# A change to a kernel

A Trainium2 kernel in Tile for eight cores. Each change is traced through the code before it is run; then its result is given, and at the end why.

## The inputs

From the reference program:

~~~python
kernel_name = 'mk_macaron_d1_jaxref_r4_fb561a'
~~~

The reference program's inputs, by name, type and shape, before any split over the cores:

~~~text
L0_attn_x: bfloat16 [8, 1024, 256]
L0_attn_w_qkv: bfloat16 [768, 256]
L0_attn_w_proj: bfloat16 [256, 256]
L0_attn_b_proj: bfloat16 [256]
L0_ffn_gate_w: bfloat16 [16, 256]
L0_ffn_gate_b: bfloat16 [16]
L0_ffn_We1: bfloat16 [16, 256, 128]
L0_ffn_be1: bfloat16 [16, 128]
L0_ffn_We2: bfloat16 [16, 128, 256]
L0_ffn_be2: bfloat16 [16, 256]
L0_ffn_We3: bfloat16 [16, 256, 128]
L0_ffn_be3: bfloat16 [16, 128]
L0_ffn_ws1: bfloat16 [256, 256]
L0_ffn_bs1: bfloat16 [256]
L0_ffn_ws2: bfloat16 [256, 256]
L0_ffn_bs2: bfloat16 [256]
L0_ffn_ws3: bfloat16 [256, 256]
L0_ffn_bs3: bfloat16 [256]
~~~

## The kernel

This version passes the check below. Lines that stand in the diff are not repeated here, as marked.

~~~python
import concourse.bass as bass
import concourse.tile as tile
from concourse import mybir
from concourse.masks import make_identity
from concourse.kernels.custom_comms.mesh import tile_mesh_allgather_device
F32 = mybir.dt.float32
BF = mybir.dt.bfloat16
U32 = mybir.dt.uint32
I32 = mybir.dt.int32
ALU = mybir.AluOpType
ACTF = mybir.ActivationFunctionType
AX = mybir.AxisListType
P = 128
NT = 4
E = 16
C = 256
# ... lines 17 to 34 stand in the diff
        dr = ctx.enter_context(tc.tile_pool(name="dr", bufs=2, space=bass.MemoryType.DRAM))
        xv = x_in[0].rearrange("(p j) d -> p j d", j=8)
        xb = cst.tile([P, 8, C], BF, name="xb")
        for h in range(2):
            nc.sync.dma_start(out=xb[:, 4 * h : 4 * h + 4, :], in_=xv[:, 4 * h : 4 * h + 4, :])
        gw_r = cst.tile([E, C], BF, name="gw_r")
        nc.scalar.dma_start(out=gw_r[:], in_=ins["L0_ffn_gate_w"][:, :])
        b_r = cst.tile([36, P], BF, name="b_r")
        nc.scalar.dma_start(out=b_r[0:16, :], in_=ins["L0_ffn_be1"][:, :])
        nc.scalar.dma_start(out=b_r[16:32, :], in_=ins["L0_ffn_be3"][:, :])
        nc.scalar.dma_start(out=b_r[32:34, :], in_=ins["L0_ffn_bs1"][:].rearrange("(m p) -> m p", m=2))
        nc.scalar.dma_start(out=b_r[34:36, :], in_=ins["L0_ffn_bs3"][:].rearrange("(m p) -> m p", m=2))
        gb = cst.tile([P, E], BF, name="gb")
        nc.scalar.dma_start(out=gb[:], in_=ins["L0_ffn_gate_b"][:].rearrange("(o e) -> o e", o=1).to_broadcast([P, E]))
        be2r = cst.tile([64, C], BF, name="be2r")
        nc.scalar.dma_start(
            out=be2r[:],
            in_=ins["L0_ffn_be2"][:, :].rearrange("e (o d) -> e o d", o=1).to_broadcast([E, 4, C]),
        )
        bs2r = cst.tile([1, 2, C], BF, name="bs2r")
        nc.scalar.dma_start(out=bs2r[:], in_=ins["L0_ffn_bs2"][:].rearrange("(a o d) -> a o d", a=1, o=1).to_broadcast([1, 2, C]))
        bpr = cst.tile([1, 2, C], BF, name="bpr")
        nc.scalar.dma_start(out=bpr[:], in_=ins["L0_attn_b_proj"][:].rearrange("(a o d) -> a o d", a=1, o=1).to_broadcast([1, 2, C]))
        ws1 = cst.tile([P, 2, 256], BF, name="ws1")
        ws3 = cst.tile([P, 2, 256], BF, name="ws3")
        ws2 = cst.tile([P, 2, 256], BF, name="ws2")
# ... lines 61 to 114 stand in the diff
            for c in range(2):
                for half in range(2):
                    pw = ps_m.tile([P, 4, P], BF, tag="m", name="pw")
                    for k in range(3):
                        nc.tensor.transpose(pw[:, k, :], wq_r[:, 3 * half + k, c::2], ident[:])
                    nc.scalar.copy(wqT[:, c, half * 384 : (half + 1) * 384], pw[:, 0:3, :].rearrange("p a b -> p (a b)"))
                pw = ps_m.tile([P, 4, P], BF, tag="m", name="pw")
# ... lines 122 to 169 stand in the diff
                k = 0
                for t in (hT, lT):
                    for c in range(2):
                        nc.tensor.matmul(
# ... lines 174 to 187 stand in the diff
            nc.vector.tensor_reduce(su[:], ex[:], axis=AX.X, op=ALU.add)
            nc.vector.reciprocal(su[:], su[:])
            pr = T(sh, "pr")
            nc.vector.tensor_tensor(pr[:], ex[:], su[:].to_broadcast(sh), op=ALU.mult)
            sc = T(sh, "sc")
            nc.vector.tensor_tensor(
                sc[:], pr[:], gb[:].rearrange("p (o e) -> p o e", o=1).to_broadcast(sh), op=ALU.add
            )
# ... lines 196 to 205 stand in the diff
            nc.vector.tensor_tensor(gsf, m[:, :, 0], m[:, :, 1], op=ALU.add)
            nc.vector.tensor_tensor(g2[:], s[:, :, 0], s[:, :, 1], op=ALU.max)
            nc.vector.tensor_tensor(gsf, gsf, g2[:], op=ALU.max)
            sh4 = [P, NT, 4, 4]
            other = gs[:].rearrange("p j (o g) -> p j o g", o=1).to_broadcast(sh4)
            mine = gs[:].rearrange("p j (g o) -> p j g o", o=1).to_broadcast(sh4)
            gt = T(sh4, "gt")
            eq = T(sh4, "eq")
            nc.vector.tensor_tensor(gt[:], other, mine, op=ALU.is_gt)
            nc.vector.tensor_tensor(eq[:], other, mine, op=ALU.is_equal)
            nc.vector.tensor_tensor(
                eq[:], eq[:], ltm[:].rearrange("p (o a) b -> p o a b", o=1).to_broadcast(sh4), op=ALU.mult
            )
            nc.vector.tensor_tensor(gt[:], gt[:], eq[:], op=ALU.add)
            rk = T([P, NT, 4, 1], "rk")
            nc.vector.tensor_reduce(rk[:], gt[:], axis=AX.X, op=ALU.add)
            nc.vector.tensor_scalar(rk[:], rk[:], 1.5, -1e30, op0=ALU.is_gt, op1=ALU.mult)
            nc.vector.tensor_tensor(
                sc[:].rearrange("p j (g e) -> p j g e", g=4),
                sc[:].rearrange("p j (g e) -> p j g e", g=4),
                rk[:].to_broadcast(sh4),
                op=ALU.add,
            )
            v8 = T([P, NT, 8], "v8")
# ... lines 230 to 290 stand in the diff
                for j in range(NT):
                    nc.tensor.matmul(
                        py[:, j, :], lhsT=uc[:, j * P : (j + 1) * P], rhs=w2, start=False, stop=False, skip_group_check=True
                    )
            for j in range(NT):
                nc.tensor.matmul(
# ... lines 297 to 329 stand in the diff
                for k in range(2):
                    nc.tensor.matmul(pk[:], lhsT=nT[:, k, j * P : (j + 1) * P], rhs=wqT[:, k, 256:768], start=(k == 0), stop=(k == 1))
                kk = hp.tile([P, 256], BF, tag="kk", name="kk")
                vv = hp.tile([P, 2, 129], BF, tag="vv", name="vv")
                nc.scalar.activation(kk[:], pk[:, 0:256], ACTF.Relu)
                nc.vector.tensor_copy(vv[:, :, 0:128], pk[:, 256:512].rearrange("p (c d) -> p c d", c=2))
                nc.gpsimd.memset(vv[:, :, 128:129], 1.0)
                kv.append((kk, vv))
            for c in range(2):
                pcx = ps_m.tile([P, 129], F32, tag="m", name="pcx")
                for j in range(NT):
# ... lines 341 to 374 stand in the diff
                    skip_group_check=True,
                )
            for j in range(NT):
                for c in range(2):
                    nc.tensor.matmul(
                        pp[:, j, :],
                        lhsT=aT[:, c, j * P : (j + 1) * P],
                        rhs=wpT[:, c, :],
                        start=False,
# ... lines 384 to 406 stand in the diff
~~~

## The check

Each version is built for the chip and then run in the instruction-level simulator with its race detector on. The run must end, and the outputs must be finite and agree with the reference within bounds. A version can fail by a data race, a semaphore race, a deadlock, NaN or inf, wrong values, a read of memory that it has not written, or a refusal by the build. The simulator fills memory that was never written with NaN and refuses most reads of bytes that still belong to an earlier tile. Tile gives a tile its slot at its first write; tiles of one tag take their slots in the order in which the code first writes them, while other ready work may be reordered; a deadlock over slots is found when the kernel is built.

## Change 1, to the kernel above

~~~diff
--- before.py
+++ after.py
@@ -17,18 +17,21 @@
 HT = NT * P
 def input_shard_spec():
     return {"L0_attn_x": (("core_a", "core_b", "hbm"), None, None)}
-def bc(ap, shape):
-    return ap.to_broadcast(shape)
+NB = 32
+BS = 64
 def kernel(tc, ins, outs):
     nc = tc.nc
     out = outs[0]
     x_in = ins["L0_attn_x"]
     from contextlib import ExitStack
+    SYNC = mybir.DependencyInfo(mybir.DependencyClass.Sync, mybir.DependencyReason.DATA)
     with ExitStack() as ctx:
         cst = ctx.enter_context(tc.tile_pool(name="cst", bufs=1))
         wk = ctx.enter_context(tc.tile_pool(name="wk", bufs=2))
         sm = ctx.enter_context(tc.tile_pool(name="sm", bufs=2))
         hp = ctx.enter_context(tc.tile_pool(name="hp", bufs=4))
+        up = ctx.enter_context(tc.tile_pool(name="up", bufs=10))
+        wbp = ctx.enter_context(tc.tile_pool(name="wbp", bufs=16))
         ps_h = ctx.enter_context(tc.tile_pool(name="ps_h", bufs=2, space=bass.MemoryType.PSUM))
         ps_y = ctx.enter_context(tc.tile_pool(name="ps_y", bufs=1, space=bass.MemoryType.PSUM))
         ps_m = ctx.enter_context(tc.tile_pool(name="ps_m", bufs=2, space=bass.MemoryType.PSUM))
@@ -61,54 +64,67 @@
         nc.sync.dma_start(out=ws1[:], in_=ins["L0_ffn_ws1"][:, :].rearrange("(p c) i -> p c i", c=2))
         nc.sync.dma_start(out=ws3[:], in_=ins["L0_ffn_ws3"][:, :].rearrange("(p c) i -> p c i", c=2))
         nc.sync.dma_start(out=ws2[:], in_=ins["L0_ffn_ws2"][:, :].rearrange("(m p) d -> p m d", m=2))
-        we1, we3, we2 = [], [], []
+        WC = 772
+        wall = cst.tile([P, E, WC], BF, name="wall")
+        wq_r = cst.tile([P, 6, C], BF, name="wq_r")
+        wp_r = cst.tile([P, 2, C], BF, name="wp_r")
         G = 4
         for g in range(E // G):
-            a = cst.tile([P, G, 2, P], BF, name=f"we1_{g}")
-            b = cst.tile([P, G, 2, P], BF, name=f"we3_{g}")
-            c_ = cst.tile([P, G, C], BF, name=f"we2_{g}")
-            nc.sync.dma_start(out=a[:], in_=ins["L0_ffn_We1"][g * G : (g + 1) * G].rearrange("e (p c) i -> p e c i", c=2))
-            nc.sync.dma_start(out=b[:], in_=ins["L0_ffn_We3"][g * G : (g + 1) * G].rearrange("e (p c) i -> p e c i", c=2))
-            nc.sync.dma_start(out=c_[:], in_=ins["L0_ffn_We2"][g * G : (g + 1) * G].rearrange("e p d -> p e d"))
-            we1.append(a)
-            we3.append(b)
-            we2.append(c_)
-        wq_r = cst.tile([P, 6, C], BF, name="wq_r")
-        nc.gpsimd.dma_start(out=wq_r[:], in_=ins["L0_attn_w_qkv"][:, :].rearrange("(o p) c -> p o c", p=P))
-        wp_r = cst.tile([P, 2, C], BF, name="wp_r")
-        nc.gpsimd.dma_start(out=wp_r[:], in_=ins["L0_attn_w_proj"][:, :].rearrange("(o p) c -> p o c", p=P))
-        ident_f = cst.tile([P, P], F32, name="ident_f")
-        make_identity(nc, ident_f[:])
+            sl = slice(g * G, (g + 1) * G)
+            nc.sync.dma_start(
+                out=wall[:, sl, 0:256], in_=ins["L0_ffn_We1"][sl].rearrange("e (p c) i -> p e (c i)", c=2)
+            )
+            nc.sync.dma_start(
+                out=wall[:, sl, 256:512], in_=ins["L0_ffn_We3"][sl].rearrange("e (p c) i -> p e (c i)", c=2)
+            )
+            nc.sync.dma_start(out=wall[:, sl, 512:768], in_=ins["L0_ffn_We2"][sl].rearrange("e p d -> p e d"))
+            if g == 0:
+                nc.sync.dma_start(out=wq_r[:], in_=ins["L0_attn_w_qkv"][:, :].rearrange("(o p) c -> p o c", p=P))
+                nc.sync.dma_start(out=wp_r[:], in_=ins["L0_attn_w_proj"][:, :].rearrange("(o p) c -> p o c", p=P))
         ident = cst.tile([P, P], BF, name="ident")
-        nc.vector.tensor_copy(ident[:], ident_f[:])
+        make_identity(nc, ident[:])
+        ltm = cst.tile([P, 4, 4], F32, name="ltm")
+        nc.vector.memset(ltm[:], 0.0)
+        for g in range(1, 4):
+            nc.vector.memset(ltm[:, g, 0:g], 1.0)
+        iota16 = cst.tile([P, E], F32, name="iota16")
+        nc.gpsimd.iota(iota16[:], pattern=[[1, E]], base=0, channel_multiplier=0, allow_small_or_imprecise_dtypes=True)
+        iota32 = cst.tile([1, NB], F32, name="iota32")
+        nc.gpsimd.iota(iota32[:], pattern=[[1, NB]], base=0, channel_multiplier=0, allow_small_or_imprecise_dtypes=True)
+        ones = cst.tile([P, P], BF, name="ones")
+        nc.vector.memset(ones[:], 1.0)
+        ones16 = cst.tile([P, E], F32, name="ones16")
+        nc.vector.memset(ones16[:], 1.0)
+        sut = cst.tile([P, P], BF, name="sut")
+        nc.gpsimd.affine_select(
+            sut[:], ones[:], pattern=[[1, P]], compare_op=ALU.is_ge, fill=0.0, base=-1, channel_multiplier=-1
+        )
+        zt = cst.tile([P, 1024], BF, name="zt")
+        nc.vector.memset(zt[:], 0.0)
         mask4 = cst.tile([64, 4], F32, name="mask4")
         nc.vector.tensor_reduce(
-            mask4[:], ident_f[0:64, 0:64].rearrange("p (e j) -> p j e", j=4), axis=AX.X, op=ALU.add
+            mask4[:], ident[0:64, 0:64].rearrange("p (e j) -> p j e", j=4), axis=AX.X, op=ALU.add
         )
         be2m = cst.tile([64, 4, C], BF, name="be2m")
         for j in range(NT):
             nc.vector.tensor_scalar(be2m[:, j, :], be2r[:], mask4[:, j : j + 1], None, op0=ALU.mult)
-        ones = cst.tile([1, P], BF, name="ones")
-        nc.vector.memset(ones[:], 1.0)
-        iota16 = cst.tile([P, E], F32, name="iota16")
-        nc.gpsimd.iota(iota16[:], pattern=[[1, E]], base=0, channel_multiplier=0, allow_small_or_imprecise_dtypes=True)
-        ltm = cst.tile([P, 4, 4], F32, name="ltm")
-        nc.vector.memset(ltm[:], 0.0)
-        for g in range(1, 4):
-            nc.vector.memset(ltm[:, g, 0:g], 1.0)
         bm = cst.tile([P, 8, 16], F32, name="bm")
         nc.vector.tensor_reduce(
-            bm[:, :, 0:1], ident_f[:].rearrange("p (h e) -> p h e", e=16), axis=AX.X, op=ALU.add
+            bm[:, :, 0:1], ident[:].rearrange("p (h e) -> p h e", e=16), axis=AX.X, op=ALU.add
         )
         nc.vector.tensor_copy(bm[:, :, 1:16], bm[:, :, 0:1].to_broadcast([P, 8, 15]))
         gwT = cst.tile([P, 2, E], BF, name="gwT")
-        bT = cst.tile([P, 36], F32, name="bT")
+        bT = cst.tile([P, 4], F32, name="bT")
         pt = ps_m.tile([P, 4, P], BF, tag="m", name="pt")
         for c in range(2):
             nc.tensor.transpose(pt[:, 0, c * E : (c + 1) * E], gw_r[:, c::2], ident[0:E, 0:E])
         nc.tensor.transpose(pt[:, 1, 0:36], b_r[:], ident[0:36, 0:36])
         nc.vector.tensor_copy(gwT[:], pt[:, 0, 0 : 2 * E].rearrange("p (c e) -> p c e", c=2))
-        nc.vector.tensor_copy(bT[:], pt[:, 1, 0:36])
+        nc.vector.tensor_copy(bT[:], pt[:, 1, 32:36])
+        nc.vector.tensor_copy(
+            wall[:, :, 768:770], pt[:, 1, 0:32].rearrange("p (k e) -> p e k", k=2)
+        )
+        nc.vector.memset(wall[:, :, 770:772], 0.0)
         wqT = cst.tile([P, 2, 768], BF, name="wqT")
         wpT = cst.tile([P, 2, C], BF, name="wpT")
         def attn_weights():
@@ -122,48 +138,50 @@
                 for k in range(2):
                     nc.tensor.transpose(pw[:, k, :], wp_r[:, k, c * P : (c + 1) * P], ident[:])
                 nc.scalar.copy(wpT[:, c, :], pw[:, 0:2, :].rearrange("p a b -> p (a b)"))
-        def rsqrt(y, var):
+        def rsqrt(y, var, n):
             ve = sm.tile([P, NT], F32, tag="ve", name="ve")
             t = sm.tile([P, NT], F32, tag="tn", name="tn")
-            nc.vector.tensor_scalar(ve[:], var, 1e-5, None, op0=ALU.add)
-            nc.vector.tensor_single_scalar(t[:].bitcast(I32), ve[:].bitcast(I32), 1, op=ALU.logical_shift_right)
-            nc.vector.tensor_scalar(
-                y[:].bitcast(I32), t[:].bitcast(I32), -1.0, 1597463007.0, op0=ALU.mult, op1=ALU.add
-            )
+            ve, t = ve[:, 0:n], t[:, 0:n]
+            nc.vector.tensor_scalar(ve, var, 1e-5, None, op0=ALU.add)
+            nc.vector.tensor_single_scalar(t.bitcast(I32), ve.bitcast(I32), 1, op=ALU.logical_shift_right)
+            nc.vector.tensor_scalar(y.bitcast(I32), t.bitcast(I32), -1.0, 1597463174.0, op0=ALU.mult, op1=ALU.add)
             for _ in range(3):
-                nc.vector.scalar_tensor_tensor(t[:], y[:], -0.5, y[:], op0=ALU.mult, op1=ALU.mult)
-                nc.vector.tensor_tensor(t[:], t[:], ve[:], op=ALU.mult)
-                nc.vector.scalar_tensor_tensor(y[:], t[:], 1.5, y[:], op0=ALU.add, op1=ALU.mult)
-        def layernorm(src, want_lo):
+                nc.vector.scalar_tensor_tensor(t, y, -0.5, y, op0=ALU.mult, op1=ALU.mult)
+                nc.vector.tensor_tensor(t, t, ve, op=ALU.mult)
+                nc.vector.scalar_tensor_tensor(y, t, 1.5, y, op0=ALU.add, op1=ALU.mult)
+        def layernorm(src, n, want_lo):
             st = sm.tile([P, NT, 6], F32, tag="st", name="st")
             mv = sm.tile([P, NT, 2], F32, tag="mv", name="mv")
             rs = sm.tile([P, NT], F32, tag="rs", name="rs")
             hi = wk.tile([P, NT, C], BF, tag="hi", name="hi")
             xf = wk.tile([P, NT, C], F32, tag="xf", name="xf") if want_lo else None
             lo = wk.tile([P, NT, C], BF, tag="lo", name="lo") if want_lo else None
-            for j in range(NT):
+            for j in range(n):
                 nc.vector.bn_stats(st[:, j, :], src[:, j, :])
                 nc.vector.bn_aggr(mv[:, j, :], st[:, j, :])
-            rsqrt(rs, mv[:, :, 1])
-            for j in range(NT):
+            rsqrt(rs[:, 0:n], mv[:, 0:n, 1], n)
+            for j in range(n):
                 dst = xf if want_lo else hi
                 nc.vector.tensor_scalar(
                     dst[:, j, :], src[:, j, :], mv[:, j, 0:1], rs[:, j : j + 1], op0=ALU.subtract, op1=ALU.mult
                 )
                 if want_lo:
                     nc.scalar.copy(hi[:, j, :], xf[:, j, :])
-                    nc.gpsimd.tensor_tensor(lo[:, j, :], xf[:, j, :], hi[:, j, :], op=ALU.subtract)
+                    nc.vector.tensor_tensor(lo[:, j, :], xf[:, j, :], hi[:, j, :], op=ALU.subtract)
             def tr(t, tag):
                 tT = wk.tile([P, 2, HT], BF, tag=tag, name=tag)
                 for c in range(2):
                     pp = ps_m.tile([P, NT, P], BF, tag="m", name="pp")
-                    for j in range(NT):
+                    for j in range(n):
                         nc.tensor.transpose(pp[:, j, :], t[:, j, c::2], ident[:])
-                    nc.scalar.copy(tT[:, c, :], pp[:].rearrange("p a b -> p (a b)"))
+                    nc.scalar.copy(tT[:, c, 0 : n * P], pp[:, 0:n, :].rearrange("p a b -> p (a b)"))
                 return tT
             hT = tr(hi, "hT")
             lT = tr(lo, "lT") if want_lo else None
-            return hT, lT
+            return hi, hT, lT
+        def T(shape, name, dt=F32):
+            return sm.tile(shape, dt, tag=name, name=name)
+        sh = [P, NT, E]
         def gate(hT, lT):
             pg = ps_m.tile([P, NT, E], F32, tag="m", name="pg")
             for j in range(NT):
@@ -174,14 +192,10 @@
                             pg[:, j, :], lhsT=t[:, c, j * P : (j + 1) * P], rhs=gwT[:, c, :], start=(k == 0), stop=(k == 3)
                         )
                         k += 1
-            sh = [P, NT, E]
-            def T(shape, name, dt=F32):
-                return sm.tile(shape, dt, tag=name, name=name)
+            mx = T([P, NT, 1], "mx")
+            nc.vector.tensor_reduce(mx[:], pg[:], axis=AX.X, op=ALU.max)
             lg = T(sh, "lg")
-            nc.vector.tensor_copy(lg[:], pg[:])
-            mx = T([P, NT, 1], "mx")
-            nc.vector.tensor_reduce(mx[:], lg[:], axis=AX.X, op=ALU.max)
-            nc.vector.tensor_tensor(lg[:], lg[:], mx[:].to_broadcast(sh), op=ALU.subtract)
+            nc.vector.tensor_tensor(lg[:], pg[:], mx[:].to_broadcast(sh), op=ALU.subtract)
             ex = T(sh, "ex")
             nc.scalar.activation(ex[:], lg[:], ACTF.Exp)
             su = T([P, NT, 1], "su")
@@ -196,10 +210,8 @@
             v = sc[:].rearrange("p j (q two) -> p (j q) two", two=2)
             m = T([P, NT * 4, 2], "m2")
             s = T([P, NT * 4, 2], "s2")
-            mf = m[:].rearrange("p a b -> p (a b)")
-            sf = s[:].rearrange("p a b -> p (a b)")
-            nc.vector.tensor_tensor(mf, v[:, :, 0], v[:, :, 1], op=ALU.max)
-            nc.vector.tensor_tensor(sf, v[:, :, 0], v[:, :, 1], op=ALU.add)
+            nc.vector.tensor_tensor(m[:].rearrange("p a b -> p (a b)"), v[:, :, 0], v[:, :, 1], op=ALU.max)
+            nc.vector.tensor_tensor(s[:].rearrange("p a b -> p (a b)"), v[:, :, 0], v[:, :, 1], op=ALU.add)
             gs = T([P, NT, 4], "gs")
             g2 = T([P, NT * 4], "g2")
             gsf = gs[:].rearrange("p a b -> p (a b)")
@@ -230,61 +242,232 @@
             i8 = T([P, NT, 8], "i8", U32)
             for j in range(NT):
                 nc.vector.max_with_indices(v8[:, j, :], i8[:, j, :], sc[:, j, :])
-            idf = T([P, NT, 2], "idf")
-            nc.vector.tensor_copy(idf[:], i8[:, :, 0:2])
-            io = iota16[:].rearrange("p (o e) -> p o e", o=1).to_broadcast(sh)
-            o1 = T(sh, "o1")
-            o2 = T(sh, "o2")
-            nc.vector.tensor_tensor(o1[:], io, idf[:, :, 0:1].to_broadcast(sh), op=ALU.is_equal)
-            nc.vector.tensor_tensor(o2[:], io, idf[:, :, 1:2].to_broadcast(sh), op=ALU.is_equal)
-            nc.vector.tensor_tensor(o1[:], o1[:], o2[:], op=ALU.add)
+            idf = T([P, 2, NT, 1], "idf")
+            nc.vector.tensor_copy(idf[:], i8[:, :, 0:2].rearrange("p j (k o) -> p k j o", o=1))
+            oh = T([P, 2, NT, E], "oh")
+            io = iota16[:].rearrange("p (o e) -> p o e", o=1).to_broadcast([P, 2 * NT, E])
+            nc.vector.tensor_tensor(
+                oh[:].rearrange("p k j e -> p (k j) e"),
+                io,
+                idf[:].rearrange("p k j o -> p (k j) o").to_broadcast([P, 2 * NT, E]),
+                op=ALU.is_equal,
+            )
+            M = T(sh, "M", BF)
+            nc.vector.tensor_tensor(M[:], oh[:, 0, :, :], oh[:, 1, :, :], op=ALU.add)
+            return pr, oh, M
+        def combine_T(pr, M):
             cm = T([P, E, NT], "cm", BF)
-            nc.vector.tensor_tensor(cm[:].rearrange("p e j -> p j e"), o1[:], pr[:], op=ALU.mult)
+            nc.vector.tensor_tensor(cm[:].rearrange("p e j -> p j e"), M[:], pr[:], op=ALU.mult)
             pc = ps_m.tile([64, P], BF, tag="m", name="pc")
             nc.tensor.transpose(pc[:], cm[:].rearrange("p e j -> p (e j)"), ident[:])
             cT = T([64, P], "cT", BF)
             nc.vector.tensor_copy(cT[:], pc[:])
+            return cT
+        def combine_bcast(cT):
             cd = dr.tile([64, P], BF, tag="cd", name="cd")
-            nc.gpsimd.dma_start(out=cd[:], in_=cT[:])
+            nc.sync.dma_start(out=cd[:], in_=cT[:])
             cb = wk.tile([P, E, HT], BF, tag="cb", name="cb")
             cdf = cd[:].rearrange("a b -> (a b)").rearrange("(o f) -> o f", o=1)
             for g in range(4):
-                nc.gpsimd.dma_start(
+                nc.sync.dma_start(
                     out=cb[:, 4 * g : 4 * g + 4, :].rearrange("p e t -> p (e t)"),
                     in_=cdf[:, g * 4 * HT : (g + 1) * 4 * HT].to_broadcast([P, 4 * HT]),
                 )
-            return cT, cb
-        def experts(hT, cT, cb):
+            return cb
+        def zero_fill(f):
+            xs = dr.tile([NB * BS, C], BF, tag=f"xs{f}", name=f"xs{f}", bufs=1)
+            z = nc.scalar.dma_start(
+                out=xs[:].rearrange("(p a) d -> p (a d)", p=P).rearrange("p (a f) -> p a f", f=1024),
+                in_=zt[:].rearrange("p (o f) -> p o f", o=1).to_broadcast([P, NB * BS * C // P // 1024, 1024]),
+            )
+            return xs, z
+        def route(pr, oh, M, hi, xs, z, f):
+            pA = ps_m.tile([P, 80], F32, tag="m", name="pA")
+            nc.tensor.matmul(
+                pA[:, 0:64], lhsT=sut[:], rhs=M[:].rearrange("p j e -> p (j e)"), start=True, stop=False, skip_group_check=True
+            )
+            for j in range(NT - 1):
+                n = NT - 1 - j
+                nc.tensor.matmul(
+                    pA[:, (j + 1) * E : 64],
+                    lhsT=ones[:],
+                    rhs=M[:, j : j + 1, :].to_broadcast([P, n, E]),
+                    start=False,
+                    stop=False,
+                    skip_group_check=True,
+                )
+            for j in range(NT):
+                nc.tensor.matmul(
+                    pA[:, 64:80], lhsT=ones[:], rhs=M[:, j, :], start=False, stop=(j == NT - 1), skip_group_check=True
+                )
+            nbi = T([P, E], "nbi", I32)
+            nb = T([P, E], "nb", I32)
+            nc.vector.tensor_scalar(nbi[:], pA[:, 64:80], float(BS - 1), None, op0=ALU.add)
+            nc.vector.tensor_single_scalar(nb[:], nbi[:], 6, op=ALU.logical_shift_right)
+            incl = T([P, E], "incl")
+            nc.vector.tensor_tensor_scan(incl[:], ones16[:], nb[:], 0.0, op0=ALU.mult, op1=ALU.add)
+            exc = T([P, 1, E], "exc")
+            nc.vector.tensor_tensor(exc[:, 0, :], incl[:], nb[:], op=ALU.subtract)
+            slot = T([P, 1, NT, E], "slot")
+            nc.vector.scalar_tensor_tensor(
+                slot[:, 0, :, :],
+                exc[:].to_broadcast(sh),
+                float(BS),
+                pA[:, 0:64].rearrange("p (j e) -> p j e", e=E),
+                op0=ALU.mult,
+                op1=ALU.add,
+            )
+            prod = T([P, 2, NT, E], "prod")
+            nc.vector.tensor_tensor(prod[:], oh[:], slot[:].to_broadcast([P, 2, NT, E]), op=ALU.mult)
+            idx = T([P, 2 * NT], "idx", U32)
+            nc.vector.tensor_reduce(idx[:], prod[:].rearrange("p k j e -> p (k j) e"), axis=AX.X, op=ALU.add)
+            cmp = T([1, NB, E], "cmp")
+            nc.vector.tensor_tensor(
+                cmp[:],
+                incl[0:1, :].rearrange("p (o e) -> p o e", o=1).to_broadcast([1, NB, E]),
+                iota32[:].rearrange("p (b o) -> p b o", o=1).to_broadcast([1, NB, E]),
+                op=ALU.is_le,
+            )
+            ebf = T([1, NB], "ebf")
+            nc.vector.tensor_reduce(ebf[:], cmp[:], axis=AX.X, op=ALU.add)
+            eb = T([1, NB], "eb", I32)
+            nc.vector.tensor_scalar(eb[:], ebf[:], float(E - 1), None, op0=ALU.min)
+            cwp = T([P, 2, NT, E], "cwp")
+            nc.vector.tensor_tensor(
+                cwp[:], oh[:], pr[:].rearrange("p (o j) e -> p o j e", o=1).to_broadcast([P, 2, NT, E]), op=ALU.mult
+            )
+            cw = T([P, 2 * NT], "cw")
+            nc.vector.tensor_reduce(cw[:], cwp[:].rearrange("p k j e -> p (k j) e"), axis=AX.X, op=ALU.add)
+            nc.vector.tensor_scalar(cw[:], cw[:], 0.5, None, op0=ALU.mult)
+            scat = []
+            for k in range(2):
+                for j in range(NT):
+                    i = nc.gpsimd.indirect_dma_start(
+                        out=xs[:],
+                        out_offset=bass.IndirectOffsetOnAxis(ap=idx[:, k * NT + j : k * NT + j + 1], axis=0),
+                        in_=hi[:, j, :],
+                        in_offset=None,
+                    )
+                    if scat:
+                        tc.declare_no_dep(i.ins, group=f"sc{f}", reason="rows of distinct slots")
+                        tc.add_manual_dep(i.ins, z.ins.name, SYNC, reason="after the zero fill")
+                    tc.add_to_no_dep_group(f"sc{f}", i.ins)
+                    scat.append(i)
+            return idx, eb, cw, scat
+        def sparse_blocks(xs, eb, scat, f):
+            xg = cst.tile([P, NB // 2, C], BF, name=f"xg{f}")
+            xsv = xs[:].rearrange("(g p) d -> p g d", p=P)
+            for q in range(4):
+                ld = nc.sync.dma_start(out=xg[:, 4 * q : 4 * q + 4, :], in_=xsv[:, 4 * q : 4 * q + 4, :])
+                for i in scat:
+                    tc.add_manual_dep(ld.ins, i.ins.name, SYNC, reason="all rows scattered")
+            ys = dr.tile([NB * BS, C], BF, tag=f"ys{f}", name=f"ys{f}", bufs=1)
+            ysv = ys[:].rearrange("(g p) d -> p g d", p=P)
+            for q in range(4):
+                _, es = nc.values_load_multi_w_load_instructions(
+                    eb[0:1, 8 * q : 8 * q + 8],
+                    engines=(mybir.EngineType.SP,),
+                    min_val=0,
+                    max_val=E - 1,
+                    skip_runtime_bounds_check_because="clamped to the expert count",
+                )
+                wbs = []
+                for b in range(8):
+                    wb = wbp.tile([P, WC], BF, tag="wb", name="wb")
+                    nc.sync.dma_start(out=wb[:], in_=wall[:, bass.ds(es[b], 1), :].rearrange("p a b -> p (a b)"))
+                    wbs.append(wb)
+                xgT = wk.tile([P, 2, HT], BF, tag="xgT", name="xgT")
+                for c in range(2):
+                    pp = ps_m.tile([P, NT, P], BF, tag="m", name="pp")
+                    for g in range(4):
+                        nc.tensor.transpose(pp[:, g, :], xg[:, 4 * q + g, c::2], ident[:])
+                    if c == 0:
+                        nc.scalar.copy(xgT[:, c, :], pp[:].rearrange("p a b -> p (a b)"))
+                    else:
+                        nc.vector.tensor_copy(xgT[:, c, :], pp[:].rearrange("p a b -> p (a b)"))
+                p1 = ps_h.tile([P, HT], F32, tag="h1", name="p1")
+                p3 = ps_h.tile([P, HT], F32, tag="h3", name="p3")
+                s = hp.tile([P, HT], BF, tag="s", name="s")
+                u = hp.tile([P, HT], BF, tag="us", name="us")
+                for b in range(8):
+                    cl = slice(b * BS, (b + 1) * BS)
+                    wb = wbs[b]
+                    for c in range(2):
+                        nc.tensor.matmul(
+                            p1[:, cl], lhsT=wb[:, c * P : (c + 1) * P], rhs=xgT[:, c, cl], start=(c == 0), stop=(c == 1)
+                        )
+                    for c in range(2):
+                        nc.tensor.matmul(
+                            p3[:, cl],
+                            lhsT=wb[:, 256 + c * P : 256 + (c + 1) * P],
+                            rhs=xgT[:, c, cl],
+                            start=(c == 0),
+                            stop=(c == 1),
+                        )
+                    nc.scalar.activation(s[:, cl], p1[:, cl], ACTF.Silu, bias=wb[:, 768:769])
+                    nc.vector.scalar_tensor_tensor(
+                        u[:, cl], p3[:, cl], wb[:, 769:770], s[:, cl], op0=ALU.add, op1=ALU.mult
+                    )
+                for k in range(2):
+                    pyb = ps_m.tile([P, 2, C], F32, tag="m", name="pyb")
+                    for b in range(4 * k, 4 * k + 4):
+                        po = (b % 2) * BS
+                        nc.tensor.matmul(
+                            pyb[po : po + BS, (b // 2) % 2, :],
+                            lhsT=u[:, b * BS : (b + 1) * BS],
+                            rhs=wbs[b][:, 512:768],
+                            start=True,
+                            stop=True,
+                        )
+                    yb = hp.tile([P, 2, C], BF, tag="yb", name="yb")
+                    if k == 0:
+                        nc.scalar.copy(yb[:], pyb[:])
+                    else:
+                        nc.vector.tensor_copy(yb[:], pyb[:])
+                    g0 = 4 * q + 2 * k
+                    nc.sync.dma_start(out=ysv[:, g0 : g0 + 2, :], in_=yb[:])
+            return ys
+        def gather(ys, idx, f):
+            yg = cst.tile([P, 2, NT, C], BF, name=f"yg{f}")
+            for j in range(NT):
+                for k in range(2):
+                    nc.gpsimd.indirect_dma_start(
+                        out=yg[:, k, j, :],
+                        out_offset=None,
+                        in_=ys[:],
+                        in_offset=bass.IndirectOffsetOnAxis(ap=idx[:, k * NT + j : k * NT + j + 1], axis=0),
+                    )
+            return yg
+        def ffn(hT, cT, cb, todo):
             py = ps_y.tile([P, NT, C], F32, tag="y", name="py")
             for b in range(2):
                 nc.tensor.matmul(
                     py[:, 2 * b : 2 * b + 2, :].rearrange("p a d -> p (a d)"),
-                    lhsT=ones[:],
+                    lhsT=ones[0:1, :],
                     rhs=bs2r[:].rearrange("o a d -> o (a d)"),
                     start=True,
                     stop=False,
                     skip_group_check=True,
                 )
-            todo = [("s", 0), ("s", 1)] + [("e", e) for e in range(E)]
-            for n, (kind, e) in enumerate(todo):
+            for kind, e in todo:
                 p1 = ps_h.tile([P, HT], F32, tag="h1", name="p1")
                 p3 = ps_h.tile([P, HT], F32, tag="h3", name="p3")
                 for c in range(2):
-                    w = we1[e // 4][:, e % 4, c, :] if kind == "e" else ws1[:, c, e * P : (e + 1) * P]
+                    w = wall[:, e, c * P : (c + 1) * P] if kind == "e" else ws1[:, c, e * P : (e + 1) * P]
                     nc.tensor.matmul(p1[:], lhsT=w, rhs=hT[:, c, :], start=(c == 0), stop=(c == 1))
                 for c in range(2):
-                    w = we3[e // 4][:, e % 4, c, :] if kind == "e" else ws3[:, c, e * P : (e + 1) * P]
+                    w = wall[:, e, 256 + c * P : 256 + (c + 1) * P] if kind == "e" else ws3[:, c, e * P : (e + 1) * P]
                     nc.tensor.matmul(p3[:], lhsT=w, rhs=hT[:, c, :], start=(c == 0), stop=(c == 1))
-                col = e if kind == "e" else 32 + e
-                col3 = 16 + e if kind == "e" else 34 + e
+                b1 = wall[:, e, 768:769] if kind == "e" else bT[:, e : e + 1]
+                b3 = wall[:, e, 769:770] if kind == "e" else bT[:, 2 + e : 3 + e]
                 s = hp.tile([P, HT], BF, tag="s", name="s")
-                nc.scalar.activation(s[:], p1[:], ACTF.Silu, bias=bT[:, col : col + 1])
-                u = hp.tile([P, HT], BF, tag="u", name="u")
-                nc.vector.scalar_tensor_tensor(u[:], p3[:], bT[:, col3 : col3 + 1], s[:], op0=ALU.add, op1=ALU.mult)
+                nc.scalar.activation(s[:], p1[:], ACTF.Silu, bias=b1)
+                u = up.tile([P, HT], BF, tag="u", name="u")
+                nc.vector.scalar_tensor_tensor(u[:], p3[:], b3, s[:], op0=ALU.add, op1=ALU.mult)
                 if kind == "e":
                     uc = hp.tile([P, HT], BF, tag="uc", name="uc")
                     nc.vector.tensor_tensor(uc[:], u[:], cb[:, e, :], op=ALU.mult)
-                    w2 = we2[e // 4][:, e % 4, :]
+                    w2 = wall[:, e, 512:768]
                 else:
                     uc = u
                     w2 = ws2[:, e, :]
@@ -297,33 +480,61 @@
                     py[:, j, :], lhsT=cT[:], rhs=be2m[:, j, :], start=False, stop=True, skip_group_check=True
                 )
             return py
-        st1 = []
-        for h in range(2):
-            hT, lT = layernorm(xb[:, 4 * h : 4 * h + 4, :], True)
-            cT, cb = gate(hT, lT)
-            st1.append((hT, cT, cb))
-        attn_weights()
+        SHARED = [("s", 0), ("s", 1)]
+        ROUTED = [("e", e) for e in range(E)]
+        def flat(ap):
+            return ap.rearrange("p a d -> p (a d)")
+        def macaron_ffn(f, srcS, srcD, dstS, dstD, after_D, after_S):
+            xs, z = zero_fill(f)
+            hiS, hTS, lTS = layernorm(srcS, NT, True)
+            hiD, hTD, lTD = layernorm(srcD, NT, True)
+            prS, ohS, MS = gate(hTS, lTS)
+            idx, eb, cw, scat = route(prS, ohS, MS, hiS, xs, z, f)
+            cTS = combine_T(prS, MS)
+            prD, ohD, MD = gate(hTD, lTD)
+            cTD = combine_T(prD, MD)
+            cbD = combine_bcast(cTD)
+            ys = sparse_blocks(xs, eb, scat, f)
+            yg = gather(ys, idx, f)
+            if f == 0:
+                attn_weights()
+            py = ffn(hTD, cTD, cbD, SHARED + ROUTED)
+            for b in range(2):
+                nc.vector.scalar_tensor_tensor(
+                    flat(dstD[:, 2 * b : 2 * b + 2, :]),
+                    flat(py[:, 2 * b : 2 * b + 2, :]),
+                    0.5,
+                    flat(srcD[:, 2 * b : 2 * b + 2, :]),
+                    op0=ALU.mult,
+                    op1=ALU.add,
+                )
+            after_D()
+            py = ffn(hTS, cTS, None, SHARED)
+            part = wk.tile([P, NT, C], F32, tag="xf", name="part")
+            for b in range(2):
+                nc.vector.scalar_tensor_tensor(
+                    flat(part[:, 2 * b : 2 * b + 2, :]),
+                    flat(py[:, 2 * b : 2 * b + 2, :]),
+                    0.5,
+                    flat(srcS[:, 2 * b : 2 * b + 2, :]),
+                    op0=ALU.mult,
+                    op1=ALU.add,
+                )
+            for j in range(NT):
+                nc.vector.scalar_tensor_tensor(
+                    part[:, j, :], yg[:, 0, j, :], cw[:, j : j + 1], part[:, j, :], op0=ALU.mult, op1=ALU.add
+                )
+                nc.vector.scalar_tensor_tensor(
+                    dstS[:, j, :], yg[:, 1, j, :], cw[:, NT + j : NT + j + 1], part[:, j, :], op0=ALU.mult, op1=ALU.add
+                )
+            after_S()
         x2 = [cst.tile([P, NT, C], F32, name=f"x2_{h}") for h in range(2)]
         x3 = [cst.tile([P, NT, C], F32, name=f"x3_{h}") for h in range(2)]
         ctxs = cst.tile([P, 2, 129], F32, name="ctxs")
         qT = [cst.tile([P, 2, HT], BF, name=f"qT_{h}") for h in range(2)]
-        for h in range(2):
-            py = experts(*st1[h])
-            for b in range(2):
-                nc.vector.scalar_tensor_tensor(
-                    x2[h][:, 2 * b : 2 * b + 2, :].rearrange("p a d -> p (a d)"),
-                    py[:, 2 * b : 2 * b + 2, :].rearrange("p a d -> p (a d)"),
-                    0.5,
-                    xb[:, 4 * h + 2 * b : 4 * h + 2 * b + 2, :].rearrange("p a d -> p (a d)"),
-                    op0=ALU.mult,
-                    op1=ALU.add,
-                )
-            nT, _ = layernorm(x2[h][:], False)
-            for c in range(2):
-                pq = ps_m.tile([P, HT], F32, tag="m", name="pq")
-                for k in range(2):
-                    nc.tensor.matmul(pq[:], lhsT=wqT[:, k, c * P : (c + 1) * P], rhs=nT[:, k, :], start=(k == 0), stop=(k == 1))
-                nc.scalar.activation(qT[h][:, c, :], pq[:], ACTF.Relu)
+        first_kv = []
+        def kv_ctx(h):
+            _, nT, _ = layernorm(x2[h][:], NT, False)
             kv = []
             for j in range(NT):
                 pk = ps_m.tile([P, 512], F32, tag="m", name="pk")
@@ -341,34 +552,63 @@
                     nc.tensor.matmul(
                         pcx[:], lhsT=kv[j][0][:, c * P : (c + 1) * P], rhs=kv[j][1][:, c, :], start=(j == 0), stop=(j == NT - 1)
                     )
-                if h == 0:
+                if not first_kv:
                     nc.vector.tensor_copy(ctxs[:, c, :], pcx[:])
                 else:
                     nc.vector.tensor_tensor(ctxs[:, c, :], ctxs[:, c, :], pcx[:], op=ALU.add)
+            first_kv.append(h)
+            for c in range(2):
+                pq = ps_h.tile([P, HT], F32, tag="h1", name="pq")
+                for k in range(2):
+                    nc.tensor.matmul(pq[:], lhsT=wqT[:, k, c * P : (c + 1) * P], rhs=nT[:, k, :], start=(k == 0), stop=(k == 1))
+                nc.scalar.activation(qT[h][:, c, :], pq[:], ACTF.Relu)
+        macaron_ffn(
+            0, xb[:, 0:4, :], xb[:, 4:8, :], x2[0][:], x2[1][:], lambda: kv_ctx(1), lambda: kv_ctx(0)
+        )
         cx = cst.tile([P, 2, P], BF, name="cx")
-        kx = cst.tile([P, 2, P], BF, name="kx")
+        kx = cst.tile([P, 2, 8], BF, name="kx")
         bmf = bm[:].rearrange("p a b -> p (a b)")
         for c in range(2):
             nc.vector.tensor_tensor(cx[:, c, :], ctxs[:, c, 0:128], bmf, op=ALU.mult)
-            nc.vector.tensor_scalar(kx[:, c, :], bmf, ctxs[:, c, 128:129], None, op0=ALU.mult)
+            nc.vector.tensor_scalar(kx[:, c, :], bm[:, :, 0], ctxs[:, c, 128:129], None, op0=ALU.mult)
         eps = 1.1920928955078125e-07
-        st2 = []
-        for h in range(2):
+        for h in (1, 0):
+            pz = ps_m.tile([P, NT, 16], F32, tag="m", name="pz")
+            for j in range(NT):
+                for c in range(2):
+                    nc.tensor.matmul(
+                        pz[:, j, c * 8 : c * 8 + 8], lhsT=qT[h][:, c, j * P : (j + 1) * P], rhs=kx[:, c, :], start=True, stop=True
+                    )
+            z = T([P, NT, 16, 1], "z")
+            zf = z[:].rearrange("p a b o -> p (a b o)")
+            nc.vector.tensor_scalar(zf, pz[:].rearrange("p a b -> p (a b)"), eps, None, op0=ALU.add)
+            nc.vector.reciprocal(zf, zf)
+            at = wk.tile([P, NT, C], BF, tag="at", name="at")
+            for b in range(2):
+                po = ps_h.tile([P, 2, C], F32, tag="h1", name="po")
+                for i in range(2):
+                    j = 2 * b + i
+                    for c in range(2):
+                        nc.tensor.matmul(
+                            po[:, i, c * P : (c + 1) * P], lhsT=qT[h][:, c, j * P : (j + 1) * P], rhs=cx[:, c, :], start=True, stop=True
+                        )
+                nc.vector.tensor_tensor(
+                    at[:, 2 * b : 2 * b + 2, :].rearrange("p a (g d) -> p (a g) d", d=16),
+                    po[:].rearrange("p a (g d) -> p (a g) d", d=16),
+                    z[:, 2 * b : 2 * b + 2, :, :].rearrange("p a g o -> p (a g) o").to_broadcast([P, 32, 16]),
+                    op=ALU.mult,
+                )
             aT = wk.tile([P, 2, HT], BF, tag="aT", name="aT")
             for c in range(2):
-                po = ps_h.tile([P, HT], F32, tag="h1", name="po")
-                pd = ps_h.tile([P, HT], F32, tag="h3", name="pd")
-                nc.tensor.matmul(po[:], lhsT=cx[:, c, :], rhs=qT[h][:, c, :], start=True, stop=True)
-                nc.tensor.matmul(pd[:], lhsT=kx[:, c, :], rhs=qT[h][:, c, :], start=True, stop=True)
-                z = wk.tile([P, HT], F32, tag="z", name="z")
-                nc.vector.tensor_scalar(z[:], pd[:], eps, None, op0=ALU.add)
-                nc.vector.reciprocal(z[:], z[:])
-                nc.vector.tensor_tensor(aT[:, c, :], po[:], z[:], op=ALU.mult)
+                pa = ps_m.tile([P, NT, P], BF, tag="m", name="pa")
+                for j in range(NT):
+                    nc.tensor.transpose(pa[:, j, :], at[:, j, c * P : (c + 1) * P], ident[:])
+                nc.scalar.copy(aT[:, c, :], pa[:].rearrange("p a b -> p (a b)"))
             pp = ps_y.tile([P, NT, C], F32, tag="y", name="pp")
             for b in range(2):
                 nc.tensor.matmul(
-                    pp[:, 2 * b : 2 * b + 2, :].rearrange("p a d -> p (a d)"),
-                    lhsT=ones[:],
+                    flat(pp[:, 2 * b : 2 * b + 2, :]),
+                    lhsT=ones[0:1, :],
                     rhs=bpr[:].rearrange("o a d -> o (a d)"),
                     start=True,
                     stop=False,
@@ -384,23 +624,14 @@
                         stop=(c == 1),
                         skip_group_check=True,
                     )
-            nc.vector.tensor_tensor(x3[h][:], x2[h][:], pp[:], op=ALU.add)
-            hT, lT = layernorm(x3[h][:], True)
-            cT, cb = gate(hT, lT)
-            st2.append((hT, cT, cb))
+            for b in range(2):
+                nc.vector.tensor_tensor(
+                    flat(x3[h][:, 2 * b : 2 * b + 2, :]), flat(x2[h][:, 2 * b : 2 * b + 2, :]), flat(pp[:, 2 * b : 2 * b + 2, :]), op=ALU.add
+                )
         ov = out.rearrange("r (p j) d -> p r j d", j=8)
-        for h in range(2):
-            py = experts(*st2[h])
-            xo = wk.tile([P, NT * C], BF, tag="xo", name="xo")
-            for b in range(2):
-                nc.vector.scalar_tensor_tensor(
-                    xo[:, 512 * b : 512 * b + 512],
-                    py[:, 2 * b : 2 * b + 2, :].rearrange("p a d -> p (a d)"),
-                    0.5,
-                    x3[h][:, 2 * b : 2 * b + 2, :].rearrange("p a d -> p (a d)"),
-                    op0=ALU.mult,
-                    op1=ALU.add,
-                )
+        xo = [wk.tile([P, NT, C], BF, tag="xo", name="xo") for h in range(2)]
+        def send(h):
             every = cst.tile([P, 8, NT * C], BF, name=f"every{h}")
-            tile_mesh_allgather_device(tc, every[:], xo[:], "R p f -> S p R f", replica_groups=[list(range(8))])
+            tile_mesh_allgather_device(tc, every[:], flat(xo[h][:]), "R p f -> S p R f", replica_groups=[list(range(8))])
             nc.sync.dma_start(out=ov[:, :, 4 * h : 4 * h + 4, :], in_=every[:].rearrange("p r (j d) -> p r j d", j=4))
+        macaron_ffn(1, x3[1][:], x3[0][:], xo[1][:], xo[0][:], lambda: send(0), lambda: send(1))
~~~

### Trace

1. The hunks in order.
 - Helpers: `bc` goes; NB=32, BS=64, `SYNC`, pools `up` (10) and `wbp` (16).
 - Weights: one `wall` [128,16,772] BF; `wq_r`, `wp_r` move to the SP queue.
 - Constants: `ident` built in BF directly; `ltm`, `iota32`, `ones` [P,P], `ones16`, `sut`, `zt`; `bT` shrinks to 4 columns, the expert biases go into `wall[:, :, 768:770]`.
 - `rsqrt`/`layernorm` gain n; the magic constant changes; `lo` moves to VectorE.
 - `gate` reads `pg` in PSUM and returns `pr, oh, M`.
 - New: `zero_fill`, `route`, `sparse_blocks`, `gather`, `ffn`, `macaron_ffn`.
 - Attention: normalisation in token layout; `kx` is [P,2,8].
 - Output: `xo` both allocated first, `send(h)`.

2. Block count. Half S has 512 tokens with 2 experts each, so 1024 rows. Blocks = sum of ceil(n_e/64), at most floor(1024/64 + 16·63/64) = floor(31.75) = 31 ≤ 32. Slots fit in 32·64 = 2048 rows of `xs`. No row is out of bounds.

3. Slot arithmetic. `sut[p,i]`: the affine value is -1 - p + i ≥ 0, so i > p keeps 1; lhsT.T @ M gives, for i, the sum over p < i: an exclusive prefix. For j=0, n=3, `pA[:, 16:64]` gains the totals of M[:,0]; j=2 gives 48:64. Columns 64:80 collect the totals. The group opens with start on columns 0:64, clearing the bank's bits; columns 64:80 then have clear bits, so the first write overwrites. The Trainium skill's PSUM page states this for first_mm over a zero region. Does the last `stop` matter? It is set only on the last. `rhs` with M[:, j:j+1, :] broadcast to [P,n,16] is a step-0 middle dimension, n·16 columns. Fine.

4. `nbi` = total+63 written to int32 and shifted by 6: ceil. `nb` I32 read by the scan and converted to fp32. incl = scan of (1*state + nb). exc = incl - nb. Slot = exc·64 + pos. The slot is converted to U32 by `tensor_reduce` of exact integers. Does an integer-output add reduction trip a low-precision check? The accumulation is fp32 inside, and the output is U32 of four bytes. The printed lines give no guard around it, nor does any printed line show the builder's rule. `tensor_reduce` writes to BF nowhere in the new code. `mask4` and `bm` reduce BF input to F32 output. Left as a risk.

5. Block expert. `cmp[b,e]` = incl[e] ≤ b; its sum counts experts finished before block b, which is the expert of block b; unused blocks give 16, clamped to 15. Good. The row is [1,...] from partition 0, and `iota32` lies on partition 0.

6. Zero fill. `xs` is 2048·256 BF = 524288 elements; per partition 4096 = 4 × 1024. Count: NB*BS*C//P//1024 = 4. `zt` is [P,1024], broadcast on the middle axis. The rows never scattered stay zero, so `xg` is finite.

7. The scatter. Can two scatters race? `declare_no_dep(group=sc{f})` is called on the second and later, before each joins the group. The first scatter depends on the zero fill through Tile. Later scatters skip the dependency on group members; since the last writer of `xs` might then be the scatter, the manual Sync edge on `z` restores the order. Slots are distinct, so rows are disjoint. The writes are of distinct addresses; an indirect DMA may look to the detector as writing the whole of `xs`, but whether it resolves actual rows is not printed. Later scatters also read `idx` and `hi`, tracked normally. Load of `xs` waits on all eight scatters by manual Sync edges: `for i in scat`. Closed.

8. Does `hi` survive? `hi` has 2 buffers: hiS, hiD for f=0, then `kv_ctx` allocates `hi` twice. The scatter reads of hiS precede the slot's reuse by the release. In f=1, two more. Order of first writes is code order. `xf`: two in layernorm, then `part` (same tag, [P,NT,C] F32), earlier ones released. Fine.

9. Slots of `sm`, bufs=2. In f=0, gate(S): `pr, oh, M` held; gate(D) takes the second slots. `route` only for S: `idx`, `cw` one each per f. `prS` is read by `combine_T(prS, MS)` and `cwp`, before. `cTS` held until `ffn(hTS,...)`, `cTD` the second; two live, bufs=2. f=1 allocates after `after_S` in code. `hT`/`lT`: hTS and hTD both live in two slots until their ffns; `kv_ctx(1)` runs inside `after_D`, calling `tr(hi,"hT")`: a third `hT`. It takes the slot of hTS, the oldest, or any free one? hTD is released after `ffn(hTD)`, which precedes `after_D`. hTS is last read by the later `ffn(hTS...)`. If slots come from a free pool, hTD's slot is free. The page on Tile says slots come from the free pool, so no rotation. Is the third `hT` blocked otherwise? No: hTD's readers come earlier. The next, `kv_ctx(0)` `hT`, comes after `ffn(hTS)`. In f=1 after_D is `send`, with no `hT`. Closed under the free pool.

10. `wbp`: 16 buffers of `wb`, 8 per q, two q in flight; each group's readers come before the group two later. `xgT` two slots. `ps_m` `pp`, `pyb` [P,2,256] F32 = 2 KiB, one bank. PSUM: ps_h 2 tags × 2 = 4, ps_y 4 KiB = 2, ps_m 2; total 8 banks. `pq` and `po` reuse h1, `po` [P,2,256] F32 2 KiB. Closed.

11. The `p1` groups: for b, columns `cl` of 64, start at c=0, stop at c=1, consecutive in issue. Does b=1's start clear bits on b=0's columns? Bits only; b=0 is complete. Interleaving with ready work in the same bank is not possible, since the writes of one tile keep order on TensorE. Does ScalarE read `p1[:, cl]` while TensorE writes the next b? Tile serialises same-bank pairs of two engines within a tile. `pyb[po:po+64, ...]`: output start 0 or 64, lhsT K=128 rows, M=64 columns; start=True for each, quadrants 0-1 or 2-3. b=4k gives (b//2)%2 = 0,0,1,1: row group g = b//2, matching `ysv` g0 = 4q+2k. For k=1: b=4..7, b//2=2,3, mod 2 = 0,1. Good. Is the column tile at 64 legal for M=64? Starts 0 and 64 are allowed.

12. Bias operands. `wb[:,768:769]` is BF as ScalarE bias with fp32 input, and `wb[:,769:770]` a BF pointer scalar for VectorE; the Trainium skill's VectorE page allows a [P,1] operand at its own dtype. `wall[:,:,768:770]` from `pt[:,1,0:32]` rearranged k e → e k: be1 at k=0, be3 at k=1. `bT` columns 0,1 bs1; 2,3 bs3. Matches `2+e`. `wall[:, :, 770:772]` memset. All 772 columns written before the dynamic read.

13. `wall[:, bass.ds(es[b],1), :]` dynamic SBUF source on SP; register values loaded with engines=SP only, the DMA is on SP. Eight values at a time; registers held over four q, freed by scope or not? 32 per f, 64 in total; register allocation is not printed as limited, and bacc allocates by liveness.

14. rsqrt: the multiply by -1.0 plus 1597463174.0 in fp32: the constant and the result round to multiples of 64–128; three Newton steps recover. 1597463174 rounds to 1597463168, under 2^31. `y` is now an AP and `y.bitcast` follows; `var` mv[:,0:n,1] is [P,n], equal.

15. Space per partition. cst: xb 4096, wall 24704, ws 3072, wq_r 3072, wp_r 1024, be2r 512, be2m 2048, bs2r+bpr 2048, ident/ones/sut 768, zt 2048, wqT 3072, wpT 1024, x2+x3 16384, qT 4096, ctxs 1032, cx 512, xg 2×8192=16384, yg 2×4096=8192, every 2×16384=32768, smalls about 2000: about 129 KB. wk ×2: hi 2048, xf 4096, lo 2048, hT 2048, lT 2048, cb 16384, xgT 2048, at 2048, aT 2048, xo 2048: 36864×2=73728. hp ×4: s, us, uc 1024 each, yb 1024, kk 512, vv 516: 5124×4=20496. up 10×1024=10240. wbp 16×1544=24704. sm ×2: about 30 small tiles, sh4 gt, eq 256 each, oh, prod, cwp 512 each, cmp 2048, others about 256: near 6.5 KB ×2=13 KB. Sum: 129+73.7+20.5+10.2+24.7+13 = about 271 KB, against about 208 KiB.

16. That sum is far over; recheck terms. cb: [P,16,512] BF = 16384, ×2 = 32768. every: [P,8,1024] BF = 16384 each, and the old kernel held the same two. Old total: weights 24576 in groups, cst without xg, yg, zt: about 102 KB; wk hi..aT with z 2048 and xo: 36864−4096+2048=34816, ×2=69632; hp s,u,uc,kk,vv 4100×4=16400; sm about 7 KB: 195 KB, which fits within about 208 KiB. Growth: xg 16384 + yg 8192 + zt 2048 + wall 128, less ident_f 512 and ones unchanged = about 26 KB; wk +4096; hp +4096 (yb; us replaces u); up 10240; wbp 24704; sm +6 KB. Added: about 75 KB.

17. Bytes again, in order, for what is certain in the new version. cst: xb 4096; gw_r 512; b_r 256; be2r 512; bs2r 1024; bpr 1024; ws 3072; wall 24704; wq_r 3072; wp_r 1024; ident, ones, sut 768; zt 2048; be2m 2048; bm 512; wqT 3072; wpT 1024; xg 16384; yg 8192; x2, x3 16384; ctxs 1032; qT 4096; cx 512; every 32768 = 128136. wk 10 tags: hi 2048, xf 4096, lo 2048, hT 2048, lT 2048, cb 16384, xgT 2048, at 2048, aT 2048, xo 2048 = 36864, ×2 = 73728. Together 201864. With hp 20496: 222360, already above the limit of about 208 KiB. up and wbp bring 257304. The x2 tile is [P,4,256] F32 = 4096, four of them 16384; xg is [P,16,256] BF = 8192, twice 16384. Each stands. All pools are entered on one ExitStack and stay open, and each tag reserves its bufs.

18. Weighing. The routing arithmetic, the scatter order and the PSUM groups close. The SBUF sum of the printed tiles exceeds even the full 224 KiB (229376 bytes) by about 28 KB before `sm`. This is met at the build, on every schedule. The forecast is a refusal for lack of space.

Verdict before the run: the build refuses it (chance of passing: 12 in 100).

### Result

The version was refused by the build.

~~~text
ValueError: Not accumulating in float32! This might be a precision bug. Fix or silence `with nc.allow_low_precision(reason=...):`
~~~

## Trying a fix

Step 4 left this as a risk: `idx` is U32 and takes an add `tensor_reduce`, which "Not accumulating in float32!" refuses. The sum belongs in F32, then a cast. Step 17's 257304 bytes against about 208 KiB is a second fault behind it, mended by sharing slots.

~~~diff
--- before.py
+++ after.py
@@ -31,6 +31,6 @@
         sm = ctx.enter_context(tc.tile_pool(name="sm", bufs=2))
         hp = ctx.enter_context(tc.tile_pool(name="hp", bufs=4))
-        up = ctx.enter_context(tc.tile_pool(name="up", bufs=10))
-        wbp = ctx.enter_context(tc.tile_pool(name="wbp", bufs=16))
+        up = ctx.enter_context(tc.tile_pool(name="up", bufs=4))
+        wbp = ctx.enter_context(tc.tile_pool(name="wbp", bufs=8))
         ps_h = ctx.enter_context(tc.tile_pool(name="ps_h", bufs=2, space=bass.MemoryType.PSUM))
         ps_y = ctx.enter_context(tc.tile_pool(name="ps_y", bufs=1, space=bass.MemoryType.PSUM))
@@ -267,5 +267,5 @@
             cd = dr.tile([64, P], BF, tag="cd", name="cd")
             nc.sync.dma_start(out=cd[:], in_=cT[:])
-            cb = wk.tile([P, E, HT], BF, tag="cb", name="cb")
+            cb = wk.tile([P, E, HT], BF, tag="cb", name="cb", bufs=1)
             cdf = cd[:].rearrange("a b -> (a b)").rearrange("(o f) -> o f", o=1)
             for g in range(4):
@@ -320,6 +320,8 @@
             prod = T([P, 2, NT, E], "prod")
             nc.vector.tensor_tensor(prod[:], oh[:], slot[:].to_broadcast([P, 2, NT, E]), op=ALU.mult)
+            idxf = T([P, 2 * NT], "idxf")
+            nc.vector.tensor_reduce(idxf[:], prod[:].rearrange("p k j e -> p (k j) e"), axis=AX.X, op=ALU.add)
             idx = T([P, 2 * NT], "idx", U32)
-            nc.vector.tensor_reduce(idx[:], prod[:].rearrange("p k j e -> p (k j) e"), axis=AX.X, op=ALU.add)
+            nc.vector.tensor_copy(idx[:], idxf[:])
             cmp = T([1, NB, E], "cmp")
             nc.vector.tensor_tensor(
@@ -356,5 +358,5 @@
             return idx, eb, cw, scat
         def sparse_blocks(xs, eb, scat, f):
-            xg = cst.tile([P, NB // 2, C], BF, name=f"xg{f}")
+            xg = cst.tile([P, NB // 2, C], BF, tag="xg", name=f"xg{f}")
             xsv = xs[:].rearrange("(g p) d -> p g d", p=P)
             for q in range(4):
@@ -377,5 +379,5 @@
                     nc.sync.dma_start(out=wb[:], in_=wall[:, bass.ds(es[b], 1), :].rearrange("p a b -> p (a b)"))
                     wbs.append(wb)
-                xgT = wk.tile([P, 2, HT], BF, tag="xgT", name="xgT")
+                xgT = wk.tile([P, 2, HT], BF, tag="lT", name="xgT")
                 for c in range(2):
                     pp = ps_m.tile([P, NT, P], BF, tag="m", name="pp")
@@ -389,5 +391,5 @@
                 p3 = ps_h.tile([P, HT], F32, tag="h3", name="p3")
                 s = hp.tile([P, HT], BF, tag="s", name="s")
-                u = hp.tile([P, HT], BF, tag="us", name="us")
+                u = hp.tile([P, HT], BF, tag="uc", name="us")
                 for b in range(8):
                     cl = slice(b * BS, (b + 1) * BS)
@@ -429,5 +431,5 @@
             return ys
         def gather(ys, idx, f):
-            yg = cst.tile([P, 2, NT, C], BF, name=f"yg{f}")
+            yg = cst.tile([P, 2, NT, C], BF, tag="yg", name=f"yg{f}")
             for j in range(NT):
                 for k in range(2):
@@ -530,5 +532,5 @@
             after_S()
         x2 = [cst.tile([P, NT, C], F32, name=f"x2_{h}") for h in range(2)]
-        x3 = [cst.tile([P, NT, C], F32, name=f"x3_{h}") for h in range(2)]
+        x3 = x2
         ctxs = cst.tile([P, 2, 129], F32, name="ctxs")
         qT = [cst.tile([P, 2, HT], BF, name=f"qT_{h}") for h in range(2)]
@@ -584,5 +586,5 @@
             nc.vector.tensor_scalar(zf, pz[:].rearrange("p a b -> p (a b)"), eps, None, op0=ALU.add)
             nc.vector.reciprocal(zf, zf)
-            at = wk.tile([P, NT, C], BF, tag="at", name="at")
+            at = wk.tile([P, NT, C], BF, tag="lo", name="at")
             for b in range(2):
                 po = ps_h.tile([P, 2, C], F32, tag="h1", name="po")
@@ -599,5 +601,5 @@
                     op=ALU.mult,
                 )
-            aT = wk.tile([P, 2, HT], BF, tag="aT", name="aT")
+            aT = wk.tile([P, 2, HT], BF, tag="lT", name="aT")
             for c in range(2):
                 pa = ps_m.tile([P, NT, P], BF, tag="m", name="pa")
~~~

The add now ends in F32, and the cast of integers below 2048 is exact. The slot changes take 71744 bytes from 257304; `sm` and small constants bring the rest to about 201700, under about 212,800. Each shared tag's earlier readers come before the later first write in the code, so no slot deadlock is expected. The dynamic loads, the scatter's declared independence and the registers are untested, so the odds stay moderate. Chance of passing: 45 in 100.

The patched version passed the check.

The run confirms that the patched version builds and agrees with the reference in the simulator; it was not run on a chip. The F32 sum and its cast cure the refusal. The pass does not prove the space fault that the try states as fact: no message showed one, and no slot edit was tested alone. Among the slots given up are the second `cb` slot, eight of 16 `wb` slots, so no second group of eight blocks is held, and six of ten `u` slots.

## Why change 1 failed

The rule comes from the message: the builder refuses an add-reduction that it judges not to accumulate in float32. It evidently goes by the output dtype, since the Trainium skill's VectorE page gives the compute as FP32 internal, and the BF inputs of the reductions into `mask4` and `bm` passed once this output was F32. Before the change, no printed add-reduction wrote an integer tile.

On a chip. The build refuses this version, so no program exists and nothing reaches a chip.

The trace in hindsight. Right outcome by a wrong cause: step 18 concludes "a refusal for lack of space", but the refusal reported is the accumulation check.

Step 4 held the real line and left it open because no printed line showed the rule. The result settles that doubt.

The space sum of step 17 recounts correctly: 128136 + 73728 + 20496 = 222360 bytes, then 257304 with `up` and `wbp`, above the limit of about 208 KiB in step 15. The excess likely was a second fault, but no message shows it, since the reduction and the slots were patched together.

Step 13's "bacc allocates by liveness" was a guess about register allocation for the dynamic loads; the patched version built with those loads unchanged.

To carry over. When a change adds a `tensor_reduce` with `op=ALU.add` into a tile that is not F32, such as a U32 index, expect the builder to refuse it unless the line stands within `nc.allow_low_precision`, which the message offers. Reduce into an F32 tile and cast with `tensor_copy`. Exact small integers do not by themselves exempt the line from the check.
